# A change to a kernel

A Trainium2 kernel in raw Bass. Each change is traced through the code before it is run; then its result is given, and at the end why.

## The inputs

The reference program's inputs, by name, type and shape:

~~~text
x: float32 [3125, 256]
src: int32 [100000]
dst: int32 [100000]
L0_gnn_w_in: float32 [256, 256]
L0_gnn_b_in: float32 [256]
L0_gnn_ln1_g: float32 [2, 256]
L0_gnn_ln1_b: float32 [2, 256]
L0_gnn_ln2_g: float32 [2, 256]
L0_gnn_ln2_b: float32 [2, 256]
L0_gnn_wq: float32 [2, 256, 256]
L0_gnn_bq: float32 [2, 256]
L0_gnn_wk: float32 [2, 256, 256]
L0_gnn_bk: float32 [2, 256]
L0_gnn_wv: float32 [2, 256, 256]
L0_gnn_bv: float32 [2, 256]
L0_gnn_wo: float32 [2, 256, 256]
L0_gnn_bo: float32 [2, 256]
L0_gnn_w1: float32 [2, 256, 1024]
L0_gnn_b1: float32 [2, 1024]
L0_gnn_w2: float32 [2, 1024, 256]
L0_gnn_b2: float32 [2, 256]
L0_ffn_Wr: float32 [256, 8]
L0_ffn_br: float32 [8]
L0_ffn_W1: float32 [8, 256, 512]
L0_ffn_b1: float32 [8, 512]
L0_ffn_W2: float32 [8, 512, 256]
L0_ffn_b2: float32 [8, 256]
L0_ffn_gamma: float32 [256]
L0_ffn_beta: float32 [256]
~~~

## The kernel

This version passes the check below. Parts that the changes do not touch are left out, as marked.

~~~python
from contextlib import ExitStack
import concourse.bass as bass
from concourse import mybir
ALU = mybir.AluOpType
ACT = mybir.ActivationFunctionType
AX = mybir.AxisListType
F32 = mybir.dt.float32
BF16 = mybir.dt.bfloat16
I32 = mybir.dt.int32
U32 = mybir.dt.uint32
N, D, E = 3125, 256, 100000
H, DH = 8, 32
# ... lines 13 to 16 left out
P = 128
# ... lines 18 to 21 left out
QD = 4
# ... lines 23 to 25 left out
G = 8
NGRP = -(-NB // G)
# ... lines 28 to 42 left out
ROW = 2 * D
OWN = D - 2 * H
WOFF = D - H
MC = ROW - OWN
# ... lines 47 to 78 left out
        self.mid = kind == "mid"
# ... lines 80 to 104 left out
def program(nc, A, out):
    ctx = ExitStack()
    with ctx, nc.allow_non_contiguous_dma(reason="index tables and columns of vectors, once"):
# ... lines 108 to 117 left out
        kv_table = scratch("kv_table", [N, ROW])
        kv_table2 = scratch("kv_table2", [N, ROW])
        q_tab = scratch("q_tab", [QT * P, QC])
        agg_d = scratch("agg_d", [NB * P + NB, MC])
# ... lines 122 to 124 left out
        src_ix = sb("src_ix", [P, NB * QD], U32)
        pen5 = sb("pen5", [P, NB, QD + 1])
# ... lines 127 to 136 left out
        stage_ix = sb("stage_ix", [P, 2, G * QD], U32)
        hot_q = sb("hot_q", [P, 4, 2 * P])
        hot_w = sb("hot_w", [P, 4, P])
        s5 = sb("s5", [P, 2, G, H, QD + 1])
# ... lines 141 to 146 left out
        stage_o = sb("stage_o", [P, 4, MC])
# ... lines 148 to 167 left out
        kv_b = part(BT * ROW, TN).rearrange("p (j c) -> p j c", j=BT)
# ... lines 169 to 183 left out
        home = part(BT * MC, TN).rearrange("p (j c) -> p j c", j=BT)
# ... lines 185 to 197 left out
        l_first = part(2 * MC, HB).rearrange("p (a c) -> p a c", a=2)
        l_home = part(2 * MC, HB).rearrange("p (a c) -> p a c", a=2)
# ... lines 200 to 217 left out
        e_pack = part(2 * P * QD, HB).rearrange("p (a e j) -> p a e j", a=2, j=QD)
        e_move = part(2 * P * QD, HB).rearrange("p (a e j) -> p a e j", a=2, j=QD)
        e_next = o
        o = e_at
        e_valid = part(NB * QD)
        e_int = part(NB * QD).bitcast(U32)
# ... lines 224 to 244 left out
        pad_q = spare(2 * QD, PADQ // 2)
# ... lines 246 to 254 left out
        assert o <= QT * QC
        o = QT * QC
        zeros = spare(NB)
        n_tab = spare(12 * NT, TN).rearrange("p (a t) -> p a t", a=12)
        n_kbu = spare(NT, TN).bitcast(U32)
# ... lines 260 to 266 stand in the diff
        S = {n: sem(n) for n in (
            "sp_passed", "pool_passed", "dve_passed", "act_passed", "pe_passed", "pool_const", "dst_in", "src_in", "ends_in", "pads", "zeroed", "prep", "prep_pe", "cuts_made", "ql_out", "quads_out",
# ... lines 269 to 275 stand in the diff
        ONLY = {"x_late": ("last",), "kv_free": ("mid",), "q_done": ("mid",), "home": ("mid", "last"), "kvc": ("in", "mid"), "up": ("mid", "last", "moe"), "gelu": ("mid", "last", "moe")}
        PS = {k: {n: sem(f"{n}_{k}") for n in (
            "x_in", "x_late", "out_free", "head", "stat", "rs_ready", "rs_step", "dve", "tok", "turned", "evac", "mm", "bank_free", "up", "gelu", "kvc", "kv_free", "q_done", "done", "home")
            if k in ONLY.get(n, PASSES)} for k in PASSES}
        W_TOTAL = {"in": 10, "mid": 26, "last": 34}
# ... lines 281 to 284 left out
        def batches(eng, kind, one, between=None):
# ... lines 286 to 292 left out
                    one(it, False)
                one(NBATCH - 1, True)
        def pairs(eng, one):
            with eng.Fori(0, NBATCH // 2) as i:
                one(i * 2, False, 0)
# ... lines 298 to 304 stand in the diff
            step(0, 0, 0, 0, True, G, G, 0)
            with eng.Fori(0, PAIRS // 3) as i:
                for g in range(6):
                    step(i * 6 + (1 + g), (1 + g) % 2, i * 3 + (1 + g) // 2, i * 3 + (2 + g) // 2, False, G, G, (1 + g) % 3)
            step(NGRP - 3, 1, PAIRS, PAIRS + 1, False, G, G, (NGRP - 3) % 3)
# ... lines 310 to 312 left out
        vec, ten, sca, gps, syn = nc.vector, nc.tensor, nc.scalar, nc.gpsimd, nc.sync
        @block.sync
        def _(sp):
# ... lines 316 to 321 left out
            def positions(k, par, n):
                rows = rel_d.rearrange("b e -> (b e)").rearrange("(a w) -> a w", a=1)[:, bass.ds(k * (G * P), n * P)]
                sp.dma_start(pos_b[:, par, 0:n * P], rows.to_broadcast([P, n * P])).then_inc(S[f"pos_in{par}"], 16)
            def load_w(kind, layer):
                todo = []
                if kind == "in":
                    todo += [(w_sq[:, :, :], A["L0_gnn_w_in"].rearrange("(a p) n -> p a n", p=P)),
                             (bias_sq[:, :], A["L0_gnn_b_in"].rearrange("(a n) -> a n", a=1).to_broadcast([TN, D]))]
                else:
                    todo += [(w_sq[:, :, :], A["L0_gnn_wo"][layer].rearrange("(a p) n -> p a n", p=P)),
                             (bias_sq[:, :], A["L0_gnn_bo"][layer:layer + 1, :].to_broadcast([TN, D])),
                             (w_up[:, :, :], A["L0_gnn_w1"][layer].rearrange("(a p) n -> p a n", p=P)),
                             (up_bias[:, :], A["L0_gnn_b1"][layer].rearrange("(f p) -> p f", p=P)),
                             (w_down[:, :, :], A["L0_gnn_w2"][layer].rearrange("(f p) n -> p f n", p=P)),
                             (bias_down[:, :], A["L0_gnn_b2"][layer:layer + 1, :].to_broadcast([TN, D])),
                             (g_col[:, 2, :], A["L0_gnn_ln2_g"][layer].rearrange("(a p) -> p a", p=P)),
                             (g_col[:, 3, :], A["L0_gnn_ln2_b"][layer].rearrange("(a p) -> p a", p=P))]
                if kind in ("in", "mid"):
                    nl = 0 if kind == "in" else layer + 1
                    for i, n in enumerate("qkv"):
                        todo += [(w_qkv[:, :, i * D:(i + 1) * D], A[f"L0_gnn_w{n}"][nl].rearrange("(a p) n -> p a n", p=P)),
                                 (row_qkv[:, i * D:(i + 1) * D], A[f"L0_gnn_b{n}"][nl:nl + 1, :].to_broadcast([TN, D]))]
                    todo += [(g_col[:, 0, :], A["L0_gnn_ln1_g"][nl].rearrange("(a p) -> p a", p=P)),
                             (g_col[:, 1, :], A["L0_gnn_ln1_b"][nl].rearrange("(a p) -> p a", p=P))]
                for o_, i_ in todo:
                    sp.dma_start(o_, i_).then_inc(S["w_in_dma"], 16)
# ... lines 348 to 350 left out
            def dense(kind):
# ... lines 352 to 359 left out
                def load_v(it):
                    sp.dma_start(own_v[:, :, :], rows(kv_in, it, D, ROW)).then_inc(s["x_in"], 16)
                def first(it, last):
# ... lines 363 to 373 left out
                    if it == 4:
                        sp.wait_ge(S["pens_out"], 32)
                        for b in range(G):
                            n = len(range(b, NB, G))
                            rows_of = pens_d[b:b + (n - 1) * G + 1:G, :].rearrange("(a g) e -> a g e", a=1)
                            sp.dma_start(pens[LANES + b * H:LANES + (b + 1) * H, 0:n * P].rearrange("p (g e) -> p g e", e=P),
                                         rows_of.to_broadcast([H, n, P])).then_inc(S["pens_in"], 16)
                        for x in range(2):
                            positions(x, x, G)
# ... lines 383 to 400 left out
                if kind == "in":
                    load_x(0)
                    cuts()
                    batches(sp, kind, first)
# ... lines 405 to 411 left out
            def staggered(kind):
                s, no, o = PS[kind], PASS_NO[kind], Staggered(kind)
                def rows(t, it, c0=0, c1=None):
                    return t.rearrange("(t p) c -> p t c", p=TN)[:, bass.ds(it * BT, BT), c0:c1]
                def load_x(it):
                    sp.dma_start(x_in[:, :, :], rows(A["x"], it)).then_inc(s["x_late"], 16)
                def load_vh(it):
# ... lines 419 to 424 stand in the diff
                        if kind == "last":
                            hold(sp, s["stat"], o.norm1(it) * BT + BT, S["sp_passed"])
                            load_x(it + 1)
                    hold(sp, s["done"], it + 1, S["sp_passed"])
                    sp.dma_start(rows(h_dram, it), h_of[p]).then_inc(S["h_out"], 16)
# ... lines 430 to 457 left out
            def edges(layer):
                def put(b, i):
                    hold(sp, S["evac"], b + layer * NB + 1, S["sp_passed"])
                    sp.dma_start(agg_d[bass.ds(b * P, P), :], stage_o[:, i % 4, :]).then_inc(S[f"agg_out{i % 4}"], 16)
                def step(k, par, tk, tn, first, nk, nn, third):
                    if not first:
                        for i in range(G - 4, G):
                            put((k - 1) * G + i, i)
                    if nn == G:
                        hold(sp, S["near"], k * (2 * G) + (layer * NB + G) * 2, S["sp_passed"])
                        positions(k + 2, par, LASTG if tk is PAIRS else G)
                    for i in range(4):
                        put(k * G + i, i)
                in_groups(sp, step)
            load_w("in", 0)
# ... lines 473 to 494 stand in the diff
            sp.dma_start(row_qkv[0:1, 2 * D:3 * D], A["L0_ffn_beta"].rearrange("(a n) -> a n", a=1)).then_inc(S["gate_in"], 16)
            staggered("last")
            sp.wait_ge(S["chosen"], 1)
            f = FE // P
            chosen = []
# ... lines 500 to 504 left out
            for i, ex in enumerate(chosen):
                sp.dma_start(w_down[:, i * f:(i + 1) * f, :], A["L0_ffn_W2"].rearrange("x (f p) n -> p (x f) n", p=P)[:, bass.ds(ex * f, f), :]).then_inc(S["downs_in"], 16)
                sp.dma_start(b2_rows[:, i, :], A["L0_ffn_b2"][bass.ds(ex, 1), :].to_broadcast([TN, D])).then_inc(S["downs_in"], 16)
            dense("moe")
        @block.gpsimd
        def _(pool):
# ... lines 511 to 533 left out
            def dense(kind):
                s, n_norm = PS[kind], count(kind, "norm")
                def homes(it):
                    gps.tensor_copy(stage_h[:, :], home_ix[:, bass.ds(it * BT, BT)]).then_inc(S["ix_staged"], 1)
                    hold(pool, S["ix_staged"], it + {"mid": 1, "last": NBATCH + 1}[kind], S["pool_passed"])
# ... lines 539 to 561 left out
            def staggered(kind):
                s, o = PS[kind], Staggered(kind)
                def homes(it):
                    gps.tensor_copy(stage_h[:, :], home_ix[:, bass.ds(it * BT, BT)]).then_inc(S["ix_staged"], 1)
                    hold(pool, S["ix_staged"], it + {"mid": 1, "last": NBATCH + 1}[kind], S["pool_passed"])
# ... lines 567 to 586 left out
            def gathers(layer):
                def group(k, par, turn, n, begin):
                    hold(pool, S["ix_group"], k + (layer * NGRP + 1), S["pool_passed"])
                    for i in range(n):
                        if not begin:
                            hold(pool, S["agg"], (k - 2) * G + (layer * NB + i + 1), S["pool_passed"])
                        for j in range(QD):
                            gps.indirect_dma_start(out=chunk[:, par * G + i, j, :], out_offset=None, in_=table,
                                                   in_offset=bass.IndirectOffsetOnAxis(ap=stage_ix[:, par, i * QD + j:i * QD + j + 1], axis=0)).then_inc(gath[par * G + i], 16)
# ... lines 596 to 633 left out
        def _(pe):
# ... lines 635 to 639 left out
            def slots_of_cuts():
# ... lines 641 to 645 left out
                ten.matmul(bank[3][:, 0:NB], row127, e_cnt, start=True, stop=True).then_inc(S["prep_pe"], 1)
                ten.matmul(bank[3][:, NB:2 * NB], row0, e_cnt, start=True, stop=True).then_inc(S["prep_pe"], 1)
                ten.matmul(bank[2][:, NB:2 * NB], shift, e_cnt, start=True, stop=True).then_inc(S["prep_pe"], 1)
# ... lines 649 to 656 left out
            def rows_of_blocks():
                pe.wait_ge(S["prep"], PREP_ROWS)
                for n, x in enumerate((contn_row, e_t0, e_t1)):
                    for a in range(2):
                        mm = ten.transpose(bank[3][0:HB, (n * 2 + a) * H:(n * 2 + a + 1) * H], x[0:H, a * HB:(a + 1) * HB], ident[0:H, 0:H])
                for a in range(2):
                    mm = ten.transpose(bank[2][0:HB, a * P:(a + 1) * P], e_nrel[:, a * HB:(a + 1) * HB], ident[:, :])
                mm.then_inc(S["prep_pe"], 1)
            def packs_of_slots():
                pe.wait_ge(S["prep"], PREP_FULL)
                for j in range(QD):
                    for a in range(2):
                        mm = ten.transpose(bank[2 + j // 2][:, (j % 2 * 2 + a) * HB:(j % 2 * 2 + a + 1) * HB], e_pack[:, a, :, j], ident[0:HB, 0:HB])
                mm.then_inc(S["prep_pe"], 1)
            def fold(kind):
                pe.wait_ge(S["w_in_dma"], 16 * W_TOTAL[kind])
                mm = None
                if kind in ("in", "mid"):
                    for c0, c1, b in ((0, 512, bank[4]), (512, 768, bank[5])):
                        for a in range(2):
                            mm = ten.matmul(b[0:TN, 0:c1 - c0], g_col[:, 1, a:a + 1].to_broadcast([P, TN]), w_qkv[:, a, c0:c1], start=(a == 0), stop=(a == 1))
                if kind in ("mid", "last"):
                    for f in range(FFN // P):
                        for a in range(2):
                            mm = ten.matmul(bank[6][:, f:f + 1], w_up[:, a, f * P:(f + 1) * P], g_col[:, 3, a:a + 1], start=(a == 0), stop=(a == 1))
                mm.then_inc(S["w_pe"], 1)
            def dense(kind, between=None):
# ... lines 684 to 688 left out
                def batch(it, last):
                    turn = used = kvc = 0
                    for stage in PASSES[kind]:
                        if stage == "turn":
                            for j in range(BT):
                                pe.wait_ge(s["tok"], it * n_turn + turn + j + 1)
                                if j >= 2:
                                    pe.wait_ge(s["evac"], it * n_turn + turn + j - 1)
                                for a in range(2):
                                    mm = ten.transpose(bank[j % 2][:, a * TN:(a + 1) * TN], tok[:, j, a * P:(a + 1) * P], ident[0:TN, 0:TN])
                                mm.then_inc(s["turned"], 1)
                            turn += BT
                        elif stage == "proj":
                            for j in range(BT):
                                pe.wait_ge(s["evac"], it * n_turn + turn - BT + j + 1)
                                pe.wait_ge(s["bank_free"], it * n_used + used + FREE[j])
                                o_ = bank[4 + j % 3][0:TN, 0:D]
                                for a in range(2):
                                    mm = ten.matmul(o_, tok_T[:, a, j * TN:(j + 1) * TN], w_sq[:, a, :], start=(a == 0), stop=(a == 1))
                                mm.then_inc(s["mm"], 1)
                            used += BT
                        elif stage == "mlp":
                            pe.wait_ge(s["evac"], it * n_turn + turn)
                            for n in range(n_mlp):
# ... lines 713 to 715 left out
                                for a in range(2):
                                    mm = ten.matmul(bank[n % 4][:, 0:cn], w_up[:, a, f * P:(f + 1) * P], tok_T[:, a, c0:c0 + cn], start=(a == 0), stop=(a == 1))
                                mm.then_inc(s["up"], 1)
                            pe.wait_ge(s["gelu"], it * n_mlp + n_mlp)
                            for j in range(BT):
                                pe.wait_ge(s["bank_free"], it * n_used + used + FREE[j])
                                o_ = bank[4 + j % 3][0:TN, 0:D]
                                for f in range(FFN // P):
                                    mm = ten.matmul(o_, up_T[:, f, j * TN:(j + 1) * TN], w_down[:, f, :], start=(f == 0), stop=(f == FFN // P - 1))
                                mm.then_inc(s["mm"], 1)
                            used += BT
                        elif stage == "qkv":
                            if it == NBATCH - 1:
                                packs_of_slots()
                            for j in range(BT):
                                pe.wait_ge(s["evac"], it * n_turn + turn - BT + j + 1)
                                if j >= 2:
                                    pe.wait_ge(s["kvc"], it * BT + j - 1)
                                for c0, c1, b in ((0, 512, bank[4 + 2 * (j % 2)]), (512, 768, bank[5 + 2 * (j % 2)])):
                                    ten.matmul(b[0:TN, 0:c1 - c0], ones[0:1, 0:TN], row_qkv[0:1, c0:c1], start=True, stop=False)
                                    for a in range(2):
                                        mm = ten.matmul(b[0:TN, 0:c1 - c0], tok_T[:, a, j * TN:(j + 1) * TN], w_qkv[:, a, c0:c1], start=False, stop=(a == 1))
                                mm.then_inc(s["mm"], 1)
                batches(pe, kind, batch, between)
            def staggered(kind):
# ... lines 741 to 743 left out
                def turn(at):
                    for j in range(BT):
                        pe.wait_ge(s["tok"], at + j + 1)
                        if j >= 2:
                            pe.wait_ge(s["evac"], at + j - 1)
                        for a in range(2):
                            mm = ten.transpose(bank[j % 2][:, a * TN:(a + 1) * TN], tok[:, j, a * P:(a + 1) * P], ident[0:TN, 0:TN])
                        mm.then_inc(s["turned"], 1)
                def project(at, used):
                    for j in range(BT):
                        pe.wait_ge(s["evac"], at + j + 1)
                        pe.wait_ge(s["bank_free"], used + FREE[j])
                        for a in range(2):
                            mm = ten.matmul(bank[4 + j % 3][0:TN, 0:D], tok_T[:, a, j * TN:(j + 1) * TN], w_sq[:, a, :], start=(a == 0), stop=(a == 1))
                        mm.then_inc(s["mm"], 1)
                def batch(it, last, p):
                    turn(o.turn1(it))
                    pe.wait_ge(s["evac"], o.turn1(it) + BT)
                    for n in range(n_mlp):
# ... lines 763 to 765 left out
                        for a in range(2):
                            mm = ten.matmul(bank[n % 4][:, 0:cn], w_up[:, a, f * P:(f + 1) * P], tok_T[:, a, c0:c0 + cn], start=(a == 0), stop=(a == 1))
# ... lines 768 to 775 left out
                    for j in range(BT):
                        pe.wait_ge(s["bank_free"], o.free_mlp(it, last) + FREE[j])
                        for f in range(FFN // P):
                            mm = ten.matmul(bank[4 + j % 3][0:TN, 0:D], up_T[:, f, j * TN:(j + 1) * TN], w_down[:, f, :], start=(f == 0), stop=(f == FFN // P - 1))
                        mm.then_inc(s["mm"], 1)
                    if kind == "mid":
# ... lines 782 to 786 left out
                        for j in range(BT):
                            pe.wait_ge(s["evac"], o.turn2(it, last) + j + 1)
                            if j >= 2:
                                pe.wait_ge(s["kvc"], it * BT + j - 1)
                            for c0, c1, b in ((0, 512, bank[4 + 2 * (j % 2)]), (512, 768, bank[5 + 2 * (j % 2)])):
                                for a in range(2):
                                    mm = ten.matmul(b[0:TN, 0:c1 - c0], tok_T[:, a, j * TN:(j + 1) * TN], w_qkv[:, a, c0:c1], start=(a == 0), stop=(a == 1))
# ... lines 794 to 797 left out
            def edges(layer):
                g0, b0 = layer * NGRP, layer * NB
                def queries(third, i, t):
                    for a in range(2):
                        mm = ten.matmul(q_bank(third, i)[:, 0:QC], hot_q[:, i % 4, a * P:(a + 1) * P], qs[:, bass.ds(t * QC + a * QC, QC)],
                                        start=(a == 0), stop=(a == 1))
# ... lines 804 to 816 stand in the diff
                    if n == 1:
                        mm = ten.transpose(b_ch[0:nk * H, 0:P], top[:, 0:nk * H], ident[:, :])
                    else:
                        mm = ten.transpose(b_ch[:, P:P + nk * H], m_lane[0:nk * H, :], ident[0:nk * H, 0:nk * H])
# ... lines 821 to 833 stand in the diff
                    maxima(k, nk, 2)
                    if nn:
                        ahead(k + 1, third + 1, 0, nn, t)
                    if not first:
                        for i in range(G - 2, G):
                            sums(1 - par, third - 1, i, (k - 1) * G + (b0 + i))
                    for i in range(max(nn, G - 3)):
                        if 0 < i < nn:
                            ahead(k + 1, third + 1, i, nn, t)
# ... lines 843 to 853 stand in the diff
            def tiles_of(visit, n):
                _, t = nc.values_load_multi_w_load_instructions(
                    t_row[0:1, bass.ds(visit, n)], engines=[mybir.EngineType.PE], min_val=0, max_val=QT - 2,
                    skip_runtime_bounds_check_because="t_row counts the tiles that begin at or before a block's first node")
                return t
            def links(layer):
                pe.wait_ge(S["ends_kept"], (layer + 1) * NGRP * 2)
                for b in range(G):
                    mm = ten.matmul(bank[0][0:H, 0:2 * NGRP * G].rearrange("p (e g b) -> p e g b", e=2, b=G)[:, :, :, b],
# ... lines 863 to 865 left out
                for a in range(2):
                    for e in range(2):
                        mm = ten.transpose(bank[1][0:HB, (a * 2 + e) * H:(a * 2 + e + 1) * H], l_max[:, 2 + e, a * HB:(a + 1) * HB], ident[0:H, 0:H])
                mm.then_inc(S["l_pe"], 1)
                pe.wait_ge(S["l_dve"], layer * L_DVE + L_FIRST)
                for a in range(2):
                    for c in range(2):
                        mm = ten.matmul(bank[2 + a][0:HB, 0:MC], l_same[:, c, a * HB:(a + 1) * HB], l_first[:, c, :], start=(c == 0), stop=(c == 1))
# ... lines 874 to 895 left out
            for a in range(2):
                for b in range(NBATCH):
                    mm = ten.matmul(bank[5][:, a:a + 1], t_sum[:, b, a * P:(a + 1) * P], ones[0:TN, 0:1], start=(b == 0), stop=(b == NBATCH - 1))
# ... lines 899 to 901 left out
            for a in range(2):
                mm = ten.matmul(bank[6][0:1, 0:NEXP], small[:, a:a + 1], w_qkv[:, 0, a * NEXP:(a + 1) * NEXP], start=(a == 0), stop=(a == 1))
            mm.then_inc(S["route_pe"], 1)
            ten.matmul(bank[7][0:TN, :], ones[0:1, 0:TN], row_qkv[0:1, D:3 * D], start=True, stop=True).then_inc(S["route_pe"], 1)
            pe.wait_ge(S["route"], R_TOPW)
            ten.matmul(bank[4][:, 0:TOPK], ones[0:1, :], small[0:1, 62:64], start=True, stop=True).then_inc(S["route_pe"], 1)
            def experts():
# ... lines 909 to 911 left out
                def turn(it):
                    for j in range(BT):
                        pe.wait_ge(s["tok"], it * BT + j + 1)
                        if j >= 2:
                            pe.wait_ge(s["evac"], it * BT + j - 1)
                        for a in range(2):
                            mm = ten.transpose(bank[j % 2][:, a * TN:(a + 1) * TN], tok[:, j, a * P:(a + 1) * P], ident[0:TN, 0:TN])
                        mm.then_inc(s["turned"], 1)
                def batch(it, last):
                    pe.wait_ge(s["evac"], it * BT + BT)
                    pe.wait_ge(S["ups_in0"], 32)
                    for n in range(n_mlp):
# ... lines 924 to 928 left out
                        for a in range(2):
                            mm = ten.matmul(bank[n % 4][:, 0:cn], w_up[:, a, f * P:(f + 1) * P], tok_T[:, a, c0:c0 + cn], start=(a == 0), stop=(a == 1))
# ... lines 931 to 936 left out
                    for j in range(BT):
                        pe.wait_ge(s["bank_free"], it * BT + FREE[j])
                        for f in range(FFN // P):
                            mm = ten.matmul(bank[4 + j % 3][0:TN, 0:D], up_T[:, f, j * TN:(j + 1) * TN], w_down[:, f, :], start=(f == 0), stop=(f == FFN // P - 1))
# ... lines 941 to 945 left out
        def _(act):
            def dense(kind):
# ... lines 948 to 950 left out
                def batch(it, last):
                    turn = mm = 0
                    for stage in PASSES[kind]:
                        if stage == "turn":
                            for j in range(BT):
                                act.wait_ge(s["turned"], it * n_turn + turn + j + 1)
                                sca.activation(tok_T[:, :, j * TN:(j + 1) * TN], bank[j % 2][:, 0:2 * TN].rearrange("p (a n) -> p a n", a=2), ACT.Copy).then_inc(s["evac"], 1)
# ... lines 958 to 963 left out
                        elif stage == "qkv":
# ... lines 965 to 967 left out
                            for j in range(BT):
                                act.wait_ge(s["mm"], it * n_mm + mm + j + 1)
                                b0, b1 = bank[4 + 2 * (j % 2)], bank[5 + 2 * (j % 2)]
                                sca.activation(qf[:, j, 0:D], b0[0:TN, 0:D], ACT.Copy)
                                sca.activation(kv_b[:, j, 0:D], b0[0:TN, D:2 * D], ACT.Copy)
                                sca.activation(kv_b[:, j, D:ROW].rearrange("p (d h) -> p h d", h=H),
# ... lines 974 to 977 left out
            def staggered(kind):
                s, o = PS[kind], Staggered(kind)
                n_mlp = FFN // P * 2
                def turned(at):
                    for j in range(BT):
                        act.wait_ge(s["turned"], at + j + 1)
                        sca.activation(tok_T[:, :, j * TN:(j + 1) * TN], bank[j % 2][:, 0:2 * TN].rearrange("p (a n) -> p a n", a=2), ACT.Copy).then_inc(s["evac"], 1)
# ... lines 985 to 996 left out
            def edges(layer):
                g0, b0 = layer * NGRP, layer * NB
                def node_near(par, turn, i, n, fresh=False):
                    if not fresh:
# ... lines 1001 to 1003 left out
                    for a in range(2):
                        sca.activation(hot_q[:, i % 4, a * P:(a + 1) * P], pos_b[:, par, i * P:(i + 1) * P], ACT.Abs, bias=row_of[:, a:a + 1]).then_inc(S["near"], 1)
                def node_hot(i, n):
                    act.wait_ge(S["near"], n * 2 + 2)
                    sca.activation(hot_q[:, i % 4, :], hot_q[:, i % 4, :], ACT.Relu, bias=ones[:, 0:1], scale=-1.0).then_inc(S["hot_q"], 1)
                def copy_self(par, third, i, n):
                    act.wait_ge(S["q_ready"], n + 1)
                    sca.activation(s5[:, par, i, :, QD], q_bank(third, i)[:, D:QC], ACT.Copy).then_inc(S["self_copied"], 1)
                def place(b, i, n, fresh=False):
                    if not fresh:
                        hold(act, S["agg"], n - 3, S["act_passed"])
                    sca.activation(hot_w[:, i % 4, :], iota_f[:, 0:P], ACT.Abs, bias=nwpos[:, bass.ds(b, 1)]).then_inc(S["wpos_near"], 1)
                    act.wait_ge(S["wpos_near"], n + 1)
                    sca.activation(hot_w[:, i % 4, :], hot_w[:, i % 4, :], ACT.Relu, bias=ones[:, 0:1], scale=-1.0).then_inc(S["wpos"], 1)
                def evacuate(k, third, i, n, fresh=False):
                    if not fresh:
                        hold(act, S[f"agg_out{i % 4}"], k * (G // 4 * 16) + (layer * (NB // 4) + i // 4) * 16, S["act_passed"])
                    act.wait_ge(S["agg"], n + 1)
# ... lines 1022 to 1029 stand in the diff
                        else:
                            node_near(1 - par1, t1 + par1, i + 4 - G, n + 4)
                        node_hot(i + 4, n + 4)
                def indices(k, par, n):
                    sca.activation(stage_ix[:, par, 0:n * QD], src_ix[:, bass.ds(k * (G * QD), n * QD)], ACT.Copy).then_inc(S["ix_group"], 1)
                def step(k, par, tk, tn, first, nk, nn, third):
                    n = k * G + b0
                    virgin = first and layer == 0
                    if not first:
                        place((k - 1) * G + (G - 1), G - 1, n - 1)
                    act.wait_ge(S["chain"], (k + g0) * CHAIN + 5)
                    sca.activation(mtab[0:nk * H, :, bass.ds(k, 1)], m_lane[0:nk * H, ::P - 1].rearrange("p (e a) -> p e a", a=1), ACT.Copy).then_inc(S["ends_kept"], 1)
                    sca.activation(pen_now[:, :], pens[LANES:P, bass.ds((k + 1) * P if nn else 0, P + 1)], ACT.Copy).then_inc(S["ends_kept"], 1)
                    if not first:
                        evacuate(k - 1, third - 1, G - 4, n - 4)
                    if nn:
                        ahead(k + 1, 1 - par, tn, third + 1, 0, nn)
                    act.wait_ge(S["chain"], (k + g0) * CHAIN + 6)
                    mine = chunk[:, par * G:par * G + nk, :, :]
                    sca.activation(w_of[:, 0:nk], s5[:, par, 0:nk, :, 0:QD].rearrange("p b h j -> p b j h"), ACT.Exp).then_inc(S["weights"], 1)
                    sca.activation(mine[:, :, 0, OWN:WOFF], s5[:, par, 0:nk, :, QD], ACT.Exp).then_inc(S["weights"], 1)
                    if nn == G:
                        indices(k + 2, par, LASTG if tk is PAIRS else G)
                    place(k * G, 0, n, virgin)
                    if not first:
                        evacuate(k - 1, third - 1, G - 3, n - 3)
                        evacuate(k - 1, third - 1, G - 2, n - 2)
                    place(k * G + 1, 1, n + 1, virgin)
                    for i in range(max(nn, G - 3)):
                        if 0 < i < nn:
                            ahead(k + 1, 1 - par, tn, third + 1, i, nn)
                        if i < (G - 3 if nn else nk):
                            if i + 2 < nk:
                                place(k * G + (i + 2), i + 2, n + (i + 2), virgin and i < 2)
                            if i:
                                evacuate(k, third, i - 1, n + (i - 1), virgin and i - 1 < 4)
                            elif not first:
                                evacuate(k - 1, third - 1, G - 1, n - 1)
                    if not nn:
                        evacuate(k, third, nk - 1, n + nk - 1)
                act.wait_ge(S["pass_over"], layer + 1)
                for x in range(2):
                    indices(x, x, G)
# ... lines 1073 to 1079 stand in the diff
            def links(layer):
                act.wait_ge(S["l_dve"], layer * L_DVE + L_ARG)
                sca.activation(l_max[:, 2:4, :], l_max[:, 2:4, :], ACT.Exp).then_inc(S["l_act"], 1)
            dense("in")
            edges(0)
            links(0)
# ... lines 1086 to 1092 left out
            def experts():
                s = PS["moe"]
                n_mlp = FFN // P * 2
                def turned(it):
                    for j in range(BT):
                        act.wait_ge(s["turned"], it * BT + j + 1)
                        sca.activation(tok_T[:, :, j * TN:(j + 1) * TN], bank[j % 2][:, 0:2 * TN].rearrange("p (a n) -> p a n", a=2), ACT.Copy).then_inc(s["evac"], 1)
# ... lines 1100 to 1110 left out
        def _(v):
# ... lines 1112 to 1126 left out
            vec.tensor_copy(o_last, o_dst.rearrange("p (c j) -> p c j", j=QD)[:, :, QD - 1]).then_inc(S["cuts_made"], 1)
# ... lines 1128 to 1146 left out
            def rows_of_nodes(j):
# ... lines 1148 to 1150 left out
                elif j == 1:
                    do(tt(n_rowf, n_rowf, n_of.rearrange("p (t a) -> p t a", a=1).to_broadcast([TN, NT, P]), ALU.is_lt))
# ... lines 1153 to 1165 left out
            def slots_of_cuts():
# ... lines 1167 to 1184 left out
                st.did(tt(e_m, rows_at, e_run[:, :, 0:1].to_broadcast([HB, 2, P]), ALU.subtract))
                v.wait_ge(S["prep_pe"], 7)
                ts(e_quad_ix, bank[3][0:HB, 2 * P:4 * P].rearrange("p (a e) -> p a e", a=2)[:, :, 0], float(QD), None, ALU.mult).then_inc(S["slot_ix"], 1)
# ... lines 1188 to 1333 left out
            def dense(kind, between=None, aside=None):
# ... lines 1335 to 1361 left out
                def head(it, taken=False):
# ... lines 1363 to 1374 left out
                    else:
                        own, z = home[:, :, 0:H], home[:, :, H:2 * H]
                        val = home[:, :, 2 * H:MC].rearrange("p j (d h) -> p j d h", h=H)
# ... lines 1378 to 1384 left out
                        for j in range(BT):
                            tt(tok[:, j, :].rearrange("p (h d) -> p d h", h=H), own_v[:, j, :].rearrange("p (d h) -> p d h", h=H),
                               den[:, j:j + 1, :].to_broadcast([TN, DH, H]), ALU.mult).then_inc(s["tok"], 1)
                        st.did(bias(h_n[kind], bias_sq))
                    assert st.n == H_STEPS[kind], (kind, st.n)
                def batch(it, last):
# ... lines 1391 to 1393 left out
                    tiles = tokens_of(it) if kind in ("last", "moe") else None
                    stages = PASSES[kind][1:]
                    def next_head():
                        if not last:
                            v.wait_ge(s["evac"], it * n_tok + n_tok)
# ... lines 1399 to 1473 left out
            def staggered(kind):
                s, o = PS[kind], Staggered(kind)
                def bias(t, b):
                    return tt(t, t, b.rearrange("p (a c) -> p a c", a=1).to_broadcast([TN, BT, D]), ALU.add)
                def head(b):
# ... lines 1479 to 1482 left out
                    val = home[:, :, 2 * H:MC].rearrange("p j (d h) -> p j d h", h=H)
# ... lines 1484 to 1488 left out
                    hd.did(tt(mine, mine, own.rearrange("p j (a h) -> p j a h", a=1).to_broadcast([TN, BT, DH, H]), ALU.mult)); hd.sync(v)
                    hd.did(tt(mine, mine, val, ALU.add)); hd.sync(v)
                    for j in range(BT):
                        tt(tok[:, j, :].rearrange("p (h d) -> p d h", h=H), own_v[:, j, :].rearrange("p (d h) -> p d h", h=H),
                           den[:, j:j + 1, :].to_broadcast([TN, DH, H]), ALU.mult).then_inc(s["tok"], 1)
# ... lines 1494 to 1519 left out
                def batch(it, last, p):
# ... lines 1521 to 1527 left out
                    if not last:
                        v.wait_ge(s["evac"], o.turn1(it) + BT)
                        head(it + 1)
                        if kind == "last":
                            projected(it + 1, o.proj(it), o.free_proj(it), g, st)
                            rooted(o.norm1(it))
                            v.wait_ge(s["evac"], o.turn0(it) + BT)
# ... lines 1535 to 1553 left out
                    if not last:
                        v.wait_ge(s["evac"], o.turn0(it) + BT)
# ... lines 1556 to 1562 left out
                    for j in range(BT):
                        v.wait_ge(s["mm"], o.turn2(it, last) + j + 1)
                        b0, b1 = bank[4 + 2 * (j % 2)][0:TN], bank[5 + 2 * (j % 2)][0:TN]
                        st.did(tt(qf[:, j, 0:D], b0[:, 0:D], row_qkv[:, 0:D], ALU.add))
                        st.did(tt(kv_b[:, j, 0:D], b0[:, D:2 * D], row_qkv[:, D:2 * D], ALU.add))
                        tt(kv_b[:, j, D:ROW].rearrange("p (d h) -> p h d", h=H), b1[:, 0:D].rearrange("p (h d) -> p h d", h=H),
# ... lines 1569 to 1573 left out
                        if not last and j < 3:
                            if j == 0:
                                rooted(o.norm1(it))
                                v.wait_ge(s["evac"], o.turn2(it, last) + BT)
# ... lines 1578 to 1591 left out
                v.wait_ge(s["evac"], BT)
# ... lines 1593 to 1596 left out
            def edges(layer):
                g0, b0 = layer * NGRP, layer * NB
                def scores(par, i, turn, n, third):
                    s = par * G + i
                    v.wait_ge(gath[s], turn * (QD * 16) + (layer * uses(s) + 1) * QD * 16)
                    v.wait_ge(S["self_copied"], n + 1)
                    k_ = chunk[:, s, :, 0:D]
                    q = q_bank(third, i)[:, 0:D].rearrange("p (a w) -> p a w", a=1).to_broadcast([P, QD, D])
                    tt(k_, k_, q, ALU.mult).then_inc(S["q_used"], 1)
                def sum_scores(par, i, n):
# ... lines 1607 to 1624 stand in the diff
                    s = s5[:, par, 0:nk, :, :]
                    pen = pen5[:, bass.ds(k * G, nk), :]
                    v.wait_ge(S["score"], n + nk)
                    ch.did(tt(s[:, :, :, 0:QD], s[:, :, :, 0:QD], pen[:, :, 0:QD].rearrange("p b (a j) -> p b a j", a=1).to_broadcast([P, nk, H, QD]), ALU.add))
# ... lines 1629 to 1640 stand in the diff
                    ch.did(vec.tensor_tensor_scan(f_lane[lanes, :], pen_now[lanes, 0:P], b_ch[lanes, 0:P], -BIG, ALU.add, ALU.max))
# ... lines 1642 to 1660 stand in the diff
                        if i < (G - 3 if nn else nk):
# ... lines 1662 to 1672 stand in the diff
                in_groups(v, step)
                v.wait_ge(S["agg"], (layer + 1) * NB)
                v.wait_ge(S["evac"], (layer + 1) * NB)
                v.sem_inc(S["edges_over"], 1)
            def links(layer):
                ls = Steps(S["l_dve"], layer * L_DVE)
# ... lines 1679 to 1700 left out
                for e, x in enumerate((l_first, l_home)):
# ... lines 1702 to 1704 left out
                    ls.did(tt(x, x, l_ge[:, :, e, :].rearrange("p a (c h) -> p a c h", c=1).to_broadcast([HB, 2, MC // H, H]), ALU.mult))
# ... lines 1706 to 1708 left out
                for a in range(2):
                    ls.did(tt(l_home[:, a, :], l_home[:, a, :], bank[2 + a][0:HB, 0:MC], ALU.add))
# ... lines 1711 to 1792 left out
~~~

## The check

Each version is built for the chip and then run in the instruction-level simulator with its race detector on. The run must end, and the outputs must be finite and agree with the reference within bounds. A version can fail by a data race, a semaphore race, a deadlock, NaN or inf, wrong values, a read of memory that it has not written, or a refusal by the build. The simulator fills memory that was never written with NaN and refuses most reads of bytes that still belong to an earlier tile. The race detector takes semaphore waits and drains, with what follows from them, as order. Queue order serves between TensorE's matmuls and transposes, except in the row-tile case below; on another engine it does not order a compute instruction's write after an earlier compute instruction's read, whatever the distance. It also counts as data races, when nothing orders them, two engines on one PSUM bank and 32-partition quadrant, reads included; two matmuls from different row tiles of one tiling mode into one bank and quadrant; and two Pool instructions in which different Q7 cores both read or both write the same 16 partitions, the cores being counted from each operand's start partition. A wait on an engine's compute instruction covers its earlier compute instructions. Most reads of SBUF or PSUM bytes last written under another tensor's name are refused, padding included.

## Change 1, to the kernel above

~~~diff
--- before.py
+++ after.py
@@ -260,7 +260,7 @@
         assert o <= QSPACE, o
         z_pad = ring[0:29, at_late:at_late + 7 * QC]
         bank = [ctx.enter_context(nc.psum_tensor(f"bank{i}", [P, 512], F32)) for i in range(8)]
-        b_q, b_acc, b_two = (bank[0], bank[1]), bank[4:7], bank[7]
+        b_q, b_acc = (bank[0], bank[1], bank[6]), (bank[4], bank[5], bank[7])
         b_ch = bank[2]
         w_of = bank[3][:, 0:G * QD * H].rearrange("p (b j h) -> p b j h", b=G, j=QD)
         chunk = ring[:, :].rearrange("p (s j w) -> p s j w", s=SLOTS, j=QD)
@@ -269,7 +269,7 @@
             "rows_ix", "rows_in", "hots", "slot_ix", "quads_in", "pens_made", "pens_out", "pad_out",
             "w_in_dma", "w_pe", "w_dve", "w_step", "kv_out", "h_out", "q_out", "q_in", "out_done", "pass_over", "edges_over",
             "pens_in", "pos_in0", "pos_in1", "near", "hot_q", "q_ready", "q_used", "self_copied", "score",
-            "chain", "lanes", "ends_kept", "weights", "z_sum", "weighed", "w_ready", "wpos_near", "wpos", "agg", "evac", "agg_out0", "agg_out1", "agg_out2", "agg_out3", "ix_staged", "ix_group",
+            "chain", "lanes", "ends_kept", "weights", "z_sum", "w_ready", "wpos_near", "wpos", "agg", "evac", "agg_out0", "agg_out1", "agg_out2", "agg_out3", "ix_staged", "ix_group",
             "l_pe", "l_dve", "l_act", "l_in", "l_home", "l_put",
             "route", "gate_in", "ups_in0", "ups_in1", "downs_in", "route_pe", "route_act", "chosen")}
         gath = [sem(f"gath{s}") for s in range(SLOTS)]
@@ -298,7 +298,7 @@
                 one(i * 2 + 1, False, 1)
             one(NBATCH - 1, True, 0)
         def q_bank(third, i):
-            return b_q[(third * G + i) % 2]
+            return b_q[(third * G + i) % 3]
         def acc_bank(third, i):
             return b_acc[(third * G + i) % 3]
         def in_groups(eng, step):
@@ -419,6 +419,9 @@
                     sp.dma_start(own_v[:, :, :], rows(kv_in, it, D, ROW)).then_inc(s["x_in"], 16)
                     sp.dma_start(h_n[kind][:, :, :], rows(h_dram, it)).then_inc(s["x_in"], 16)
                 def batch(it, last, p):
+                    if last and kind == "mid":
+                        for x in range(2):
+                            positions(x, x, G)
                     if not last:
                         hold(sp, s["tok"], o.turn1(it) + 1, S["sp_passed"])
                         load_vh(it + 1)
@@ -473,22 +476,20 @@
             kv_out = kv_table
             dense("in")
             edges(0)
-            sp.wait_ge(S["edges_over"], 1)
-            for x in range(2):
-                positions(x, x, G)
-            load_w("mid", 0)
             kv_in, kv_out = kv_table, kv_table2
             def firsts(layer):
                 for i in range(4):
                     sp.wait_ge(S[f"agg_out{i}"], (layer + 1) * (NB // 4) * 16)
                 sp.dma_start(l_first, agg_d[0:NB * P, :].rearrange("(a b e) c -> b a e c", a=2, e=P)[:, :, P - 1, :]).then_inc(S["l_in"], 16)
+            sp.wait_ge(S["edges_over"], 1)
             firsts(0)
+            load_w("mid", 0)
             staggered("mid")
             kv_in = kv_table2
             edges(1)
             sp.wait_ge(S["edges_over"], 2)
+            firsts(1)
             load_w("last", 1)
-            firsts(1)
             sp.dma_start(w_qkv[:, 0, 0:2 * NEXP].rearrange("p (a n) -> p a n", a=2), A["L0_ffn_Wr"].rearrange("(a p) n -> p a n", p=P)).then_inc(S["gate_in"], 16)
             sp.dma_start(row_qkv[0:1, 0:NEXP], A["L0_ffn_br"].rearrange("(a n) -> a n", a=1)).then_inc(S["gate_in"], 16)
             sp.dma_start(row_qkv[0:1, D:2 * D], A["L0_ffn_gamma"].rearrange("(a n) -> a n", a=1)).then_inc(S["gate_in"], 16)
@@ -804,13 +805,13 @@
                     mm.then_inc(S["q_ready"], 1)
                 def sums(par, third, i, n, fresh=False):
                     s = par * G + i
-                    pe.wait_ge(S["w_ready"], n + 1)
+                    pe.wait_ge(S["w_ready"], n * 2 + 2)
                     pe.wait_ge(S["wpos"], n + 1)
                     if not fresh:
                         pe.wait_ge(S["evac"], n - 2)
-                    for j in range(QD // 2):
+                    for j in range(QD):
                         lo = OWN if j == 0 else D
-                        mm = ten.matmul(acc_bank(third, i)[:, lo - OWN:MC], hot_w[:, i % 4, :], chunk[:, s, j, lo:ROW], start=(j == 0), stop=(j == QD // 2 - 1), skip_group_check=True)
+                        mm = ten.matmul(acc_bank(third, i)[:, lo - OWN:MC], hot_w[:, i % 4, :], chunk[:, s, j, lo:ROW], start=(j == 0), stop=(j == QD - 1), skip_group_check=True)
                     mm.then_inc(S["agg"], 1)
                 def maxima(k, nk, n):
                     hold(pe, S["chain"], (k + g0) * CHAIN + (2 if n == 1 else 5), S["pe_passed"])
@@ -821,13 +822,13 @@
                     mm.then_inc(S["lanes"], 1)
                 def ahead(k1, third, i, nn, t):
                     n = k1 * G + (b0 + i)
-                    if nn == G or i + 2 < nn:
-                        pe.wait_ge(S["hot_q"], n + 3)
+                    if nn == G or i + 3 < nn:
+                        pe.wait_ge(S["hot_q"], n + 4)
                         hold(pe, S["q_used"], n + 1, S["pe_passed"])
-                        queries(third, i + 2, t[i])
+                        queries(third, i + 3, t[i])
                 def step(k, par, tk, tn, first, nk, nn, third):
                     if nn:
-                        t = tiles_of((k + 1) * G + 2, G if nn == G else nn - 2)
+                        t = tiles_of((k + 1) * G + 3, G if nn == G else nn - 3)
                     maxima(k, nk, 1)
                     if not first:
                         sums(1 - par, third - 1, G - 3, k * G + (b0 - 3))
@@ -843,11 +844,11 @@
                         if i < (G - 3 if nn else nk):
                             sums(par, third, i, k * G + (b0 + i), first and layer == 0 and i < 3)
                 pe.wait_ge(S["q_in"], (layer + 1) * (NBATCH + 1) * 16)
-                t = tiles_of(0, 2)
-                for x in range(2):
+                t = tiles_of(0, 3)
+                for x in range(3):
                     hold(pe, S["hot_q"], b0 + x + 1, S["pe_passed"])
                     queries(0, x, t[x])
-                t = tiles_of(2, G)
+                t = tiles_of(3, G)
                 for i in range(G):
                     ahead(0, 0, i, G, t)
                 in_groups(pe, step)
@@ -1022,8 +1023,8 @@
                     sca.activation(stage_o[:, i % 4, :], acc_bank(third, i)[:, 0:MC], ACT.Copy).then_inc(S["evac"], 1)
                 def ahead(k1, par1, t1, third, i, nn):
                     n = k1 * G + (b0 + i)
-                    if nn == G or i + 1 < nn:
-                        copy_self((par1 + (i + 1) // G) % 2, third + (i + 1) // G, (i + 1) % G, n + 1)
+                    if nn == G or i + 2 < nn:
+                        copy_self((par1 + (i + 2) // G) % 2, third + (i + 2) // G, (i + 2) % G, n + 2)
                     if nn == G or i + 4 < nn:
                         if i + 4 < G:
                             node_near(par1, t1, i + 4, n + 4)
@@ -1073,7 +1074,8 @@
                 for x in range(4):
                     node_near(0, 0, x, b0 + x, layer == 0)
                     node_hot(x, b0 + x)
-                copy_self(0, 0, 0, b0)
+                for x in range(2):
+                    copy_self(0, 0, x, b0 + x)
                 for i in range(G):
                     ahead(0, 0, 0, 0, i, G)
                 in_groups(act, step)
@@ -1607,18 +1609,10 @@
                     v.wait_ge(S["q_used"], n + 1)
                     vec.tensor_reduce(s5[:, par, i, :, 0:QD].rearrange("p h j -> p j h"),
                                       chunk[:, par * G + i, :, 0:D].rearrange("p j (h d) -> p j h d", h=H), AX.X, ALU.add).then_inc(S["score"], 1)
-                two = b_two[:, :].rearrange("p (j d h) -> p j d h", j=2, h=H)
-                def weigh(par, i, n, fresh=False):
-                    val = chunk[:, par * G + i, :, D:ROW].rearrange("p j (d h) -> p j d h", h=H)
-                    w = w_of[:, i].rearrange("p j (a h) -> p j a h", a=1)
-                    tt(val[:, 0:2], val[:, 0:2], w[:, 0:2].to_broadcast([P, 2, DH, H]), ALU.mult).then_inc(S["weighed"], 1)
-                    if not fresh:
-                        v.wait_ge(S["w_ready"], n)
-                    tt(two, val[:, 2:4], w[:, 2:4].to_broadcast([P, 2, DH, H]), ALU.mult).then_inc(S["weighed"], 1)
-                def halve(par, i, n):
-                    v.wait_ge(S["weighed"], n * 2 + 2)
-                    val = chunk[:, par * G + i, 0:2, D:ROW].rearrange("p j (d h) -> p j d h", h=H)
-                    tt(val, val, two, ALU.add).then_inc(S["w_ready"], 1)
+                def weigh(par, i, e):
+                    val = chunk[:, par * G + i, 2 * e:2 * e + 2, D:ROW].rearrange("p j (d h) -> p j d h", h=H)
+                    w = w_of[:, i, 2 * e:2 * e + 2].rearrange("p j (a h) -> p j a h", a=1)
+                    tt(val, val, w.to_broadcast([P, 2, DH, H]), ALU.mult).then_inc(S["w_ready"], 1)
                 def step(k, par, tk, tn, first, nk, nn, third):
                     n = k * G + b0
                     ch = Steps(S["chain"], (k + g0) * CHAIN)
@@ -1629,12 +1623,12 @@
                     ch.sync(v)
                     ch.did(vec.tensor_reduce(top[:, 0:nk * H].rearrange("p (b h) -> p b h", h=H), s, AX.X, ALU.max))
                     if not first:
-                        weigh(1 - par, G - 3, n - 3)
+                        weigh(1 - par, G - 3, 0)
                     ch.sync(v)
                     ch.did(tt(s[:, :, :, QD], s[:, :, :, QD], pen[:, :, QD:QD + 1].to_broadcast([P, nk, H]), ALU.add))
                     if not first:
-                        halve(1 - par, G - 3, n - 3)
-                        weigh(1 - par, G - 2, n - 2)
+                        weigh(1 - par, G - 3, 1)
+                        weigh(1 - par, G - 2, 0)
                     v.wait_ge(S["lanes"], (k + g0) * 2 + 1)
                     v.wait_ge(S["ends_kept"], (k + g0) * 2)
                     lanes = slice(0, nk * H)
@@ -1642,19 +1636,18 @@
                     ch.sync(v)
                     ch.did(vec.tensor_tensor_scan(m_lane[lanes, ::-1], pen_now[lanes, 1:P + 1][:, ::-1], f_lane[lanes, ::-1], -BIG, ALU.add, ALU.max))
                     if not first:
-                        halve(1 - par, G - 2, n - 2)
+                        weigh(1 - par, G - 2, 1)
                     if nn:
                         scores(1 - par, 0, tn, n + nk, third + 1)
                     if not first:
-                        weigh(1 - par, G - 1, n - 1)
+                        weigh(1 - par, G - 1, 0)
+                        weigh(1 - par, G - 1, 1)
                     if nn:
                         sum_scores(1 - par, 0, n + nk)
                     v.wait_ge(S["lanes"], (k + g0) * 2 + 2)
                     m = b_ch[:, P:P + nk * H].rearrange("p (b h a) -> p b h a", h=H, a=1).to_broadcast([P, nk, H, QD + 1])
                     ch.did(tt(s, s, m, ALU.subtract))
                     assert ch.n == CHAIN
-                    if not first:
-                        halve(1 - par, G - 1, n - 1)
                     for i in range(max(nn, G - 3)):
                         if i + 1 < nn:
                             scores(1 - par, i + 1, tn, n + (nk + i + 1), third + 1)
@@ -1662,11 +1655,11 @@
                             if i == 0:
                                 v.wait_ge(S["weights"], (k + g0) * 2 + 2)
                                 vec.tensor_reduce(chunk[:, par * G:par * G + nk, 0, WOFF:D], w_of[:, 0:nk].rearrange("p b j h -> p b h j"), AX.X, ALU.add).then_inc(S["z_sum"], 1)
-                            weigh(par, i, n + i, first and layer == 0 and i == 0)
+                            weigh(par, i, 0)
                         if i + 1 < nn:
                             sum_scores(1 - par, i + 1, n + (nk + i + 1))
                         if i < (G - 3 if nn else nk):
-                            halve(par, i, n + i)
+                            weigh(par, i, 1)
                 for i in range(G):
                     scores(0, i, 0, b0 + i, 0)
                     sum_scores(0, i, b0 + i)
~~~

### Trace

1. The hunks in order.
 - Banks: query banks become 0, 1, 6; accumulators become 4, 5, 7; `b_two` (bank 7) goes.
 - Semaphore `weighed` goes.
 - `q_bank` rotates mod 3.
 - SP: `positions(0/1)` moves into the last batch of the mid pass; `load_w` goes after `firsts`, both layers.
 - PE: `sums` waits `w_ready >= n*2+2` and runs four matmuls; queries run three blocks ahead; the `tiles_of` offsets become 3.
 - ACT: `copy_self` runs two blocks ahead.
 - DVE: `weigh(par, i, e)` scales two of four quads in place; `halve` and its waits go.

2. Does the bank rotation agree on every engine? The index is `third*G+i` with third = k mod 3 and G = 8. Block number 8k+i mod 3 equals 8(k mod 3)+i mod 3, so blocks rotate without a jump. Query n+3 from PE `ahead` falls on n's bank, and `third - 1` at third 0 gives -8+i, still consistent. Banks 0, 1, 6 / 2 / 3 / 4, 5, 7 are disjoint.

3. Can query n+3 overwrite bank n%3 while n is being read? PE does `hold(pe, S["q_used"], n + 1, ...)`. `q_used` comes from the `scores` product, which waited `S["self_copied"], n + 1`, so both the ACT and the DVE read are over. ACT reads n+2 only after `q_ready >= n+3`. No bank has two engines at once.

4. Who used bank 6 before the first query of x = 2? In the qkv stage, j odd uses banks 6 and 7. PE starts queries after `q_in` reaches (NBATCH+1)*16. The q table needs the last `qf` write from a bank, at a later j on ACT (in) or DVE (mid), and completion of that covers the earlier bank 6 reads. The lines that issue the q DMAs are left out, but any correct q load has to follow `qf`. After edges, `fold` waits for `w_in_dma`, loaded by SP after `edges_over`. DVE raises that after all `agg` and `evac`, which cover the query reads too. Closed.

5. Bank 7 as accumulator: the first layer's `sums` at i = 2 is fresh, with no `evac` wait. Its `w_ready` wait follows DVE `weigh`, which followed ACT's `weights`, later than ACT's qkv reads of bank 7. In layer 1 the DVE reads of bank 7 precede `weigh` on DVE itself. Later blocks wait `evac >= n-2`, so block n-3 has left the bank. Closed.

6. `w_ready` count: for n = 0, e = 0 and e = 1 raise it to 2; PE needs 2. At the group boundary the order is 5/0, 5/1, 6/0, 6/1, 7/0, 7/1, then 0/0, 0/1 of the next group. Block n always finishes at 2n+2, across the layer offset b0 as well. In the last step `range(max(0, 5))` with `i < nk` issues each once where nk is at most 5, as the unchanged loop already required.

7. The aggregate itself: previously quads 0+2 and 1+3 were weighted, added and summed by two matmuls. Now each of four is weighted by w[0:2] or w[2:4] and all four are accumulated, j = 0 with `start=True` from OWN = 240, so columns 0..271, then 16..271. The sum is the same. The Trainium skill's PSUM page says the first matmul clears the bank's bits and overwrites, and later ones add; j = 0 covers every column the others add to. Columns OWN:WOFF (second `weights` increment) and WOFF:D (`z_sum`, an earlier DVE instruction) are covered by the `w_ready` wait.

8. Did the removed DVE waits carry another order? `w_of` in bank 3 is rewritten by ACT after `chain` value 6, the subtract. `weigh(1-par, G-1, 0)` and `weigh(1-par, G-1, 1)` precede it, so their reads are covered. The in-place write touches D:ROW; the gather landed there before `scores` waited on `gath`, and regathering waits `agg`. Scan buffers are guarded by `lanes`, `ends_kept` and `ch.sync`, all kept: `f_lane` in step k overwrites after `lanes` value 2 of step k-1, which required `chain` 5. `sum_scores` rewriting s5[1-par] follows DVE's earlier wait on `weights` of group k-1. `weigh` takes one PSUM input, legal for VectorE.

9. Does the deeper self copy overwrite s5 too early? In step k, ACT `ahead` with i = 6 writes s5[par, 0, :, QD] for group k+2, while the two Exp reads of group k were on the same engine; queue order gives no write-after-read there. The write waits for query (k+2)G, issued after `q_used` of (k+1)G+5. That score is DVE loop trip i = 4 of step k, after the trip-0 wait `S["weights"], (k + g0) * 2 + 2`. Thus the Exps are finished. i = 7 depends on score 6, later still. DVE's subtract is covered by ACT's chain 6 wait.

10. Prologue and tail counts. PE issues queries 0, 1, 2, then `ahead(0, i)` issues 3..10 from `tiles_of(3, G)`; step k loads (k+1)G+3 onward. ACT copies 0, 1, then 2..9. With a short last group of four, `tiles_of` loads 1, PE issues index 3 at i = 0, ACT copies 2 and 3 at i = 0, 1; indices 0..2 came from the previous group. No block is skipped or doubled. LASTG's own definition is left out.

11. Deadlock? PE `ahead(n)` needs `hot_q` n+4, made by ACT `ahead(n-1)`, which first copies n+1, needing query n+1 from PE `ahead(n-2)`. DVE score n needs copy n from ACT `ahead(n-2)`. At a boundary, PE `sums(G-3)` needs weigh 5/1, issued before DVE waits for `lanes` 1; `maxima` 2 then follows. Sums 6 and 7 need evacuations 3 and 4, and the latter is in ACT before its chain 6 wait. Every dependence points backwards.

12. `positions` late in mid: the last batch is emitted once, outside the Fori, so `pos_in` totals hold. The old readers ended before `edges_over`. Earlier code loaded pos_b before mid and kept it through, so nothing in mid writes it. `load_w` after `firsts` waits only on `agg_out`, whose DMAs SP has already issued. The old code had both transfers' destinations live together, so they do not overlap.

13. No fault is found. The riskiest new access is the ACT write of s5 for group k+2 over the Exp's input, closed by the DVE `weights` wait through `q_used` and `q_ready`. The forecast is a pass; the remainder is in left-out lines such as `node_near`'s wait and the q loads.

Verdict before the run: it passes the check (chance of passing: 85 in 100).

### Result

The version passed the check.

## Why change 1 passed

A near version failed with a data race:

~~~text
PsumBankConflict: PSUM bank conflict (core 0): Activation WRITE(bank3) and the earlier DVE READ(bank3) both use PSUM bank 3, partitions 0-31, and nothing orders them: the earlier instruction is DVE instruction #512 and engine Activation is only synchronized with DVE instructions through #511.
Prior Instruction I-18027 : DVE TensorTensor out=[dt.float32@ring_set+15616:[[32768, 128], [512, 2], [1, 256]]] in=[dt.float32@ring_set+15616:[[32768, 128], [512, 2], [1, 256]], dt.float32@bank3_set+240:[[512, 128], [8, 2], [0, 32], [1, 8]]] op=AluOpType.mult  update:S[w_ready]++1
[cut]
~~~

From that version to this one:

~~~diff
--- before.py
+++ after.py
@@ -1642,4 +1642,5 @@
                     if not first:
                         weigh(1 - par, G - 1, 0)
+                        weigh(1 - par, G - 1, 1)
                     if nn:
                         sum_scores(1 - par, 0, n + nk)
@@ -1648,6 +1649,4 @@
                     ch.did(tt(s, s, m, ALU.subtract))
                     assert ch.n == CHAIN
-                    if not first:
-                        weigh(1 - par, G - 1, 1)
                     for i in range(max(nn, G - 3)):
                         if i + 1 < nn:
~~~

The tightest place is the reuse of `w_of`, in `bank[3]`. Step k of DVE finishes the previous group's `weigh` calls, which read `w_of`. ACT then rewrites it with the `ACT.Exp` whose output is `w_of[:, 0:nk]`, after `act.wait_ge(S["chain"], (k + g0) * CHAIN + 6)`. The sixth `ch.did` is the subtract `tt(s, s, m, ALU.subtract)`.

The check states that a wait on an engine's compute instruction covers its earlier compute instructions, so every read of the old weights must stand before the subtract. Here both `weigh(1 - par, G - 1, 0)` and `weigh(1 - par, G - 1, 1)` do.

The near version put the latter after the subtract. Its message names that read: `bank3_set+240` is block 7, quads 2 and 3 (7·32 + 2·8 = 240). The read is DVE instruction #512, and Activation is synchronized only through #511, which fits the subtract. ACT's write of bank 3 could then meet the read.

The message and the check's bank rule decide the case. The Trainium skill's PSUM page says two engines on one bank and quadrant at once raise a hardware error. The near version on a chip: not run.

The trace in hindsight. The forecast was right. Step 8 decided it: it asked whether ACT's rewrite of `w_of` after `chain` 6 could meet a late read, and placed both last `weigh` calls before the subtract. Step 13 ranked the `s5` write as riskiest; step 9 had closed that one soundly. 

The pass settles, for the simulator, the doubts of steps 4, 10 and 13 over the left-out q loads, the definition of LASTG and the wait in `node_near`. Step 10's group of four rested on that unseen definition.

To carry over. When a consumer on one engine is split or moved around an instruction whose count releases another engine to overwrite its input, check that every read of that input still stands before the counted instruction; in PSUM, check it for the whole bank.
